# A change to a kernel

A Trainium2 kernel in raw Bass. Each change is traced through the code before it is run; then its result is given, and at the end why.

## The inputs

The reference program's inputs, by name, type and shape:

~~~text
x: float32 [128, 32, 256]
ctx_1024: float32 [128, 257, 256]
L0_xattn_Wq: float32 [256, 256]
L0_xattn_bq: float32 [256]
L0_xattn_Wk: float32 [256, 256]
L0_xattn_bk: float32 [256]
L0_xattn_Wv: float32 [256, 256]
L0_xattn_bv: float32 [256]
L0_xattn_Wo: float32 [256, 256]
L0_xattn_bo: float32 [256]
L0_attn_in_w: float32 [512, 256]
L0_attn_in_b: float32 [512]
L0_attn_conv_w: float32 [512, 1, 3]
L0_attn_conv_b: float32 [512]
L0_attn_x_proj_w: float32 [80, 512]
L0_attn_x_proj_b: float32 [80]
L0_attn_dt_w: float32 [512, 64]
L0_attn_dt_b: float32 [512]
L0_attn_A_log: float32 [512, 16]
L0_attn_D_param: float32 [512]
L0_attn_out_w: float32 [256, 512]
L0_attn_out_b: float32 [256]
L0_ffn_w_gate: float32 [1024, 256]
L0_ffn_w_up: float32 [1024, 256]
L0_ffn_w_down: float32 [256, 1024]
~~~

## The kernel

This version passes the check below. Parts that the changes do not touch are left out, as marked.

~~~python
import concourse.bass as bass
from concourse import mybir
from contextlib import ExitStack
SEQS, LEN, DIM, KEYS = 128, 32, 256, 257
INNER, STATES, RANK, HIDDEN = 512, 16, 64, 1024
P = 128
BLOCKS = 8
TOK = SEQS * LEN // BLOCKS
BSEQ = SEQS // BLOCKS
GROUPS = TOK // P
GSEQ = P // LEN
HALVES = DIM // P
TILES = INNER // P
KT = HIDDEN // P
CHUNK = 2
CPT = STATES // CHUNK
SLOTS = TILES * CPT
BG = 4
EPS = 1e-5
MAGIC = 12582912.0
SCALE = DIM ** -0.5
XROWS = RANK + STATES
PAIRED = (1, 4, 7)
A, B, C, D, E, F = range(6)
DT_BANK = (D, E, F, D)
CAP = 60.0
RING = 4
LEAD = {"scalar": 1, "gpsimd": 1, "vector": 0, "tensor": -1}
def _agenda():
    post = [(1, "y_last", 0), (2, "out_proj", 0), (3, "out_proj", 1), (3, "x2", 0), (4, "x2", 1), (4, "stats3", 0),
            (5, "norm3", 0), (7, "x_max", 0), (7, "scale_x", 0), (8, "round_x", 0), (8, "x_turn", 0),
            (9, "x_evac", 0)]
    for g in range(GROUPS):
        at = 10 + 4 * g
        post += [(at, "up", 2 * g), (at, "tanh", 2 * g), (at + 1, "gate", 2 * g),
                 (at + 1, "up", 2 * g + 1), (at + 1, "tanh", 2 * g + 1), (at + 2, "gate", 2 * g + 1),
                 (at + 2, "h_max", g), (at + 3, "scale_h", g), (at + 4, "round_h", g), (at + 4, "h_turn", g),
                 (at + 5, "h_evac", g), (at + 6, "down", g), (at + 7, "finish", g)]
    pre = [(1, "stats1", 0), (2, "norm1", 0), (4, "key_bias", 0), (4, "turn1", 0), (5, "evac1", 0),
           (5, "query", 0), (6, "q_evac", 0)]
    for g in range(GROUPS):
        at = 7 + 2 * g
        pre += [(at, "score", g), (at + 1, "s_max", g), (at + 1, "exp", g), (at + 1, "last_key", g),
                (at + 2, "p_turn", g), (at + 2, "p_sum", g), (at + 2, "p_evac", g), (at + 3, "attend", g),
                (at + 3, "z_evac", g), (at + 4, "z_turn", g), (at + 4, "zt_evac", g)]
    pre += [(18, "attn_out", 0), (18, "attn_out", 1), (18, "x1", 0), (19, "x1", 1), (19, "stats2", 0),
            (20, "norm2", 0), (22, "turn2", 0), (22, "evac2", 0)]
    for m, (a, b, c) in enumerate(((22, 23, 23), (23, 23, 24), (24, 24, 25), (24, 25, 25))):
        pre += [(a, "mix_in", m), (b, "h_evac_u", m), (c, "conv", m)]
    pre += [(24, "tanh_u", 0), (25, "silu", 0), (26, "tanh_u", 1), (26, "silu", 1), (27, "x_proj", 0),
            (27, "x_dbl", 0), (28, "dt", 0), (28, "cap", 0), (29, "softplus", 0), (29, "delta", 0),
            (29, "b_load", 0), (29, "b_load", 1), (30, "b_load", 2), (30, "dt", 1), (30, "cap", 1),
            (31, "softplus", 1), (31, "b_load", 3), (31, "delta", 1)]
    return {slot: [("post", p, g) for t, p, g in post if min(t, SLOTS - 1) == slot] +
                  [("pre", p, g) for t, p, g in sorted(pre, key=lambda e: e[0]) if t == slot]
            for slot in range(SLOTS)}
AGENDA = _agenda()
def perceiver_layer(nc, t, out):
    f32, bf16 = mybir.dt.float32, mybir.dt.bfloat16
    ALU, ACT, AX = mybir.AluOpType, mybir.ActivationFunctionType, mybir.AxisListType
    ctx = ExitStack()
    with ctx:
        def sb(name, shape, dt=f32):
            return ctx.enter_context(nc.sbuf_tensor(name, shape, dt))
        per_block = {}
        def sem(name, per):
            s = ctx.enter_context(nc.semaphore(name))
            per_block[id(s)] = (s, per)
            return s
        def reach(eng, s, block, count):
            value = block * per_block[id(s)][1] + count
            if not isinstance(value, int) or value > 0:
                eng.wait_ge(s, value)
        def after(eng, s, block, count):
            if count > 0:
                reach(eng, s, block, count)
        ident = sb("ident", [P, P])
        ident_b = sb("ident_b", [P, P], bf16)
        own_seq = sb("own_seq", [P, GSEQ])
# ... lines 80 to 101 left out
        pw = sb("pw", [P, GROUPS])
        x_in = [sb(f"x_in{i}", [P, GROUPS, DIM]) for i in range(2)]
        res = sb("res", [P, GROUPS, DIM])
        u = [sb(f"u{i}", [P, TILES, TOK]) for i in range(2)]
        delta = sb("delta", [P, TILES, TOK])
        w = sb("w", [P, TILES, TOK])
        brep = sb("brep", [P, STATES, TOK])
        y = sb("y", [P, TILES, TOK])
        decay = [sb(f"decay{i}", [P, CHUNK, BSEQ, LEN]) for i in range(2)]
        state = [sb(f"state{i}", [P, CHUNK, TOK]) for i in range(RING)]
        keys_t = [sb(f"keys_t{i}", [P, GSEQ, HALVES, KEYS]) for i in range(2)]
        keys_n = sb("keys_n", [P, GSEQ, 2, DIM])
        keys_l = sb("keys_l", [GSEQ, DIM])
        xn_t = sb("xn_t", [P, HALVES, TOK])
        q_t = sb("q_t", [P, HALVES, TOK])
        xn = sb("xn", [P, GROUPS, DIM])
        z_t = xn[:, :, :].rearrange("p g d -> p (g d)").rearrange("p (h t) -> p h t", h=HALVES)
        probs = [sb(f"probs{i}", [P, KEYS]) for i in range(2)]
        p_last = sb("p_last", [P, GSEQ])
        p_t = sb("p_t", [P, 2, P])
        pl_t = sb("pl_t", [GSEQ, P])
        z = sb("z", [P, DIM])
        h_pad = [sb(f"h_pad{i}", [P, BSEQ, LEN + 2]) for i in range(2)]
        tanh_u = q_t
        x_dbl = sb("x_dbl", [XROWS, TOK])
        junk = z
        xq_t = sb("xq_t", [P, HALVES, TOK], bf16)
        sg = sb("sg", [P, HIDDEN])
        hid = sb("hid", [P, HIDDEN])
        hq = sb("hq", [P, HIDDEN], bf16)
        xn3 = hid[:, :].rearrange("p (g d) -> p g d", g=GROUPS)
        xq = hq[:, :].rearrange("p (g d) -> p g d", g=GROUPS)
        hq_t = sb("hq_t", [P, KT, P], bf16)
        raw = [sb(f"raw{k}", [P, GROUPS, 6]) for k in range(3)]
        mv = [sb(f"mv{k}", [P, GROUPS, 2]) for k in range(3)]
        ve = [sb(f"ve{k}", [P, GROUPS]) for k in range(3)]
        rstd = [sb(f"rstd{k}", [P, GROUPS]) for k in range(3)]
# ... lines 139 to 149 left out
        hm = sb("hm", [P, GROUPS])
        ht = sb("ht", [P, GROUPS])
        hr = sb("hr", [P, GROUPS])
        sh = sb("sh", [P, GROUPS])
        beta = sb("beta", [P, GROUPS])
        wait_v = sb("wait_v", [P, 1])
        wait_p = sb("wait_p", [P, 1])
        hs = sb("hs", [P, GROUPS])
        hs127 = sb("hs127", [P, GROUPS])
        acc = ctx.enter_context(nc.psum_tensor("acc", [P, 2, TOK], f32))
        bank = ctx.enter_context(nc.psum_tensor("bank", [P, 6, TOK], f32))
        turned = bank[:, C, :].bitcast(bf16)
        stage = brep[:, :, :].rearrange("p n t -> p (n t)")
# ... lines 163 to 179 left out
        prep_p = sem("prep_p", 0)
# ... lines 181 to 191 left out
        rstd_ready = [sem(f"rstd_ready{k}", 1) for k in range(3)]
        xn_ready = [sem(f"xn_ready{k}", GROUPS) for k in range(3)]
# ... lines 194 to 204 left out
        probs_ready = sem("probs_ready", GROUPS)
        rsum_ready = sem("rsum_ready", GROUPS)
        p_last_ready = sem("p_last_ready", GROUPS)
        p_turned = sem("p_turned", GROUPS)
# ... lines 209 to 226 left out
        delta_ready = sem("delta_ready", TILES)
        w_done = sem("w_done", TILES)
        decay_ready = sem("decay_ready", SLOTS)
        input_ready = sem("input_ready", SLOTS)
        scan_done = sem("scan_done", SLOTS)
# ... lines 232 to 249 left out
        hid_ready = sem("hid_ready", 2 * GROUPS)
# ... lines 251 to 260 left out
        block = ctx.enter_context(nc.Block())
        def slots(engine, j, pre, scan, post):
            for slot in range(SLOTS):
                at = slot + LEAD[engine]
                if at < 0 and post:
                    yield "chunk", j - 2, at + SLOTS
                if 0 <= at < SLOTS and scan:
                    yield "chunk", j - 1, at
                if at >= SLOTS and pre:
                    yield "chunk", j, at - SLOTS
                for stage, part, g in AGENDA[slot]:
                    if stage == "post" and post:
                        yield part, j - 2, g
                    if stage == "pre" and pre:
                        yield part, j, g
        def phases(phase, eng):
            phase(0, 0, True, False, False)
            phase(1, 1, True, True, False)
            with eng.Fori(1, BLOCKS // 2) as i:
                phase(2 * i, 0, True, True, True)
                phase(2 * i + 1, 1, True, True, True)
            phase(BLOCKS, 0, False, True, True)
            phase(BLOCKS + 1, 1, False, False, True)
        @block.sync
        def _(sp):
            sp.dma_start(ident[:, :], t["ident"]).then_inc(w_loaded, 16)
            sp.dma_start(own_seq[:, :], t["own_seq"]).then_inc(w_loaded, 16)
            sp.dma_start(wq_s, t["Wq"]).then_inc(w_loaded, 16)
            sp.dma_start(wk_s, t["Wk"]).then_inc(w_loaded, 16)
            sp.dma_start(wv_s, t["Wv"]).then_inc(w_loaded, 16)
            sp.dma_start(o_w[:, :, :], t["WoT"]).then_inc(w_loaded, 16)
            for i, n in enumerate(("bq", "bk", "bv")):
                sp.dma_start(bias_s[:, i, :], t[n]).then_inc(w_loaded, 16)
            sp.dma_start(vo_row[:, :], t["bo"].partition_broadcast(P)).then_inc(w_loaded, 16)
            sp.dma_start(ob_row[:, :], t["out_b"].partition_broadcast(P)).then_inc(w_loaded, 16)
            sp.dma_start(in_w[:, :, :], t["in_wT"]).then_inc(w_loaded, 16)
            sp.dma_start(xp_w[:, :, :], t["x_proj_wT"]).then_inc(w_loaded, 16)
            sp.dma_start(dt_w[:, :], t["dt_wT"]).then_inc(w_loaded, 16)
            sp.dma_start(out_w[:, :, :], t["out_wT"]).then_inc(w_loaded, 16)
            sp.dma_start(cols[:, 0:7, :], t["cols"]).then_inc(w_loaded, 16)
            sp.dma_start(neg_a[:, :, :], t["A_log"]).then_inc(w_loaded, 16)
            sp.dma_start(xp_b[:, :], t["x_proj_b"]).then_inc(w_loaded, 16)
            sp.dma_start(ffn_f[0], t["w_gateT"]).then_inc(f_loaded, 16)
            sp.dma_start(ffn_f[1], t["w_upT"]).then_inc(f_loaded, 16)
            sp.dma_start(ffn_f[2], t["w_downT0"]).then_inc(f_loaded, 16)
            sp.dma_start(ffn_f[3], t["w_downT1"]).then_inc(f_loaded, 16)
            def phase(j, par, pre, scan, post):
                def load_keys_t(g):
                    reach(sp, scores_done, j, g - 1)
                    sp.dma_start(keys_t[g % 2][:, :, :, :], t["keys_t"][j * GROUPS + g])\
                        .then_inc(keys_t_loaded[g % 2], 16)
                def load_keys_n(g):
                    reach(sp, z_done, j, g)
                    sp.dma_start(keys_n[:, :, :, :], t["keys_n"][j * GROUPS + g]).then_inc(keys_n_loaded, 16)
                    sp.dma_start(keys_l[:, :], t["keys_l"][j * GROUPS + g]).then_inc(keys_n_loaded, 16)
                if pre:
                    reach(sp, x1_stored, j - 2, 16)
                    sp.dma_start(x_in[par][:, :, :], t["x"][j]).then_inc(x_loaded, 16)
                if pre:
                    load_keys_t(0)
                    load_keys_t(1)
                    load_keys_n(0)
                    load_keys_t(2)
                    load_keys_n(1)
                    load_keys_t(3)
                    load_keys_n(2)
                    load_keys_n(3)
                    reach(sp, res_biased[1], j, 1)
                    sp.dma_start(t["x1_scratch"][j], x_in[par][:, :, :]).then_inc(x1_stored, 16)
                    reach(sp, x_dbl_ready, j, 1)
                    reach(sp, b_loaded[BG - 1], j - 1, 16)
                    sp.dma_start(t["b_scratch"], x_dbl[RANK:XROWS, :]).then_inc(b_stored, 16)
                if post:
                    reach(sp, out_ready, j - 2, GROUPS)
                    sp.dma_start(out[j - 2], res[:, :, :]).then_inc(out_stored, 16)
                    reach(sp, out_stored, j - 2, 16)
                if scan:
                    reach(sp, x1_stored, j - 1, 16)
                    sp.dma_start(res[:, :, :], t["x1_scratch"][j - 1]).then_inc(res_loaded, 16)
            phases(phase, sp)
            sp.wait_ge(out_stored, 16 * BLOCKS)
            sp.wait_ge(x1_stored, 16 * BLOCKS)
            sp.wait_ge(b_stored, 16 * BLOCKS)
        @block.gpsimd
        def _(pool):
            nc.gpsimd.memset(ones, 1.0).then_inc(prep_p, 1)
            nc.gpsimd.memset(eps4[:, :], EPS).then_inc(prep_p, 1)
            nc.gpsimd.memset(magic[:, :], MAGIC).then_inc(prep_p, 1)
            nc.gpsimd.memset(pw[:, :], -0.5).then_inc(prep_p, 1)
            for i in range(2):
                nc.gpsimd.memset(h_pad[i][:, :, :], 0.0).then_inc(prep_p, 1)
                nc.gpsimd.memset(decay[i][:, :, :, :], 0.0).then_inc(prep_p, 1)
            pool.wait_ge(prep_p, 8)
            pool.wait_ge(w_ready, 1)
            def norm(k, block_, src, dst):
                reach(pool, moments_ready[k], block_, GROUPS)
                nc.gpsimd.tensor_tensor(ve[k][:, :], mv[k][:, :, 1], eps4[:, :], ALU.add).then_inc(var_ready[k], 1)
                reach(pool, var_ready[k], block_, 1)
                nc.gpsimd.tensor_tensor(rstd[k][:, :], ve[k][:, :], pw[:, :], ALU.pow).then_inc(rstd_ready[k], 1)
                reach(pool, rstd_ready[k], block_, 1)
                nc.gpsimd.tensor_tensor(wait_p[:, :], pw[:, 0:1], pw[:, 0:1], ALU.add)
                for g in range(GROUPS):
                    nc.gpsimd.tensor_scalar(dst[:, g, :], src[:, g, :], mv[k][:, g, 0:1], rstd[k][:, g:g + 1],
                                            ALU.subtract, ALU.mult).then_inc(xn_ready[k], 1)
            def add_row(k, block_, x, row):
                nc.gpsimd.tensor_tensor(x[:, :, :], x[:, :, :], row[:, :].unsqueeze(1).to_broadcast((P, GROUPS, DIM)),
                                        ALU.add).then_inc(res_biased[k], 1)
            def phase(j, par, pre, scan, post):
                for part, b, g in slots("gpsimd", j, pre, scan, post):
                    if part == "chunk":
                        m, c = divmod(g, CPT)
                        if c == 0:
                            reach(pool, w_done, b, m + 1)
                        if m == 0:
                            reach(pool, b_loaded[c * CHUNK * BG // STATES], b, 16)
                        reach(pool, summed, b, g - RING + 1)
                        nc.gpsimd.tensor_tensor(
                            state[g % RING][:, :, :],
                            w[:, m, :].unsqueeze(1).to_broadcast((P, CHUNK, TOK)),
                            brep[:, c * CHUNK:(c + 1) * CHUNK, :], ALU.mult).then_inc(input_ready, 1)
                    elif part == "norm3":
                        norm(2, b, res, xn3)
                    elif part == "norm1":
                        norm(0, b, x_in[par], xn)
                        reach(pool, xn_ready[0], b, GROUPS)
                        add_row(0, b, x_in[par], vo_row)
                    elif part == "norm2":
                        norm(1, b, x_in[par], xn)
                        reach(pool, xn_ready[1], b, GROUPS)
                        add_row(1, b, x_in[par], ob_row)
                    elif part == "last_key":
                        reach(pool, probs_ready, b, g + 1)
                        if g >= 1:
                            reach(pool, p_turned, b, g)
                        nc.gpsimd.tensor_tensor(p_last[:, :], own_seq[:, :],
                                                probs[g % 2][:, KEYS - 1:KEYS].to_broadcast((P, GSEQ)),
                                                ALU.mult).then_inc(p_last_ready, 1)
            phases(phase, pool)
        @block.scalar
        def _(act):
            act.wait_ge(w_loaded, 16 * 18)
            nc.scalar.activation(neg_a[:, :, :], neg_a[:, :, :], ACT.Exp).then_inc(prep_a, 1)
            act.wait_ge(prep_a, 1)
            nc.scalar.activation(neg_a[:, :, :], neg_a[:, :, :], ACT.Copy, scale=-1.0).then_inc(prep_a, 1)
            act.wait_ge(w_ready, 1)
            act.wait_ge(prep_p, 8)
            def phase(j, par, pre, scan, post):
                for part, b, g in slots("scalar", j, pre, scan, post):
                    if part == "chunk":
                        m, c = divmod(g, CPT)
                        if c == 0:
                            reach(act, delta_ready, b, m + 1)
                        reach(act, scan_done, b, g - 1)
                        d = delta[:, m, :].rearrange("p (q l) -> p q l", l=LEN)[:, :, 1:LEN]
                        for i in range(CHUNK):
                            n = c * CHUNK + i
                            last = nc.scalar.activation(decay[g % 2][:, i, :, 1:LEN], d, ACT.Exp,
                                                        scale=neg_a[:, m, n:n + 1])
                        last.then_inc(decay_ready, 1)
                    elif part == "scale_x":
                        reach(act, alphas_ready, b, 3)
                        for i in range(GROUPS):
                            nc.scalar.activation(xn3[:, i, :], xn3[:, i, :], ACT.Identity, bias=magic[:, 0:1],
                                                 scale=sx[:, i:i + 1]).then_inc(x_scaled, 1)
                    elif part == "x_evac":
                        reach(act, xq_turned, b, 1)
                        nc.scalar.activation(xq_t[:, :, :].rearrange("p h t -> p (h t)"), turned,
                                             ACT.Copy).then_inc(xq_t_ready, 1)
                    elif part == "tanh":
                        reach(act, gate_done, b, g + 1)
                        after(act, hid_ready, b, g - 1)
                        nc.scalar.activation(sg[:, g % 2 * TOK:(g % 2 + 1) * TOK], bank[:, A, :], ACT.Tanh,
                                             scale=ag[:, g // 2:g // 2 + 1]).then_inc(gate_tanh, 1)
                    elif part == "scale_h":
                        reach(act, hscale_ready, b, g + 1)
                        nc.scalar.activation(hid[:, :], hid[:, :], ACT.Identity, bias=magic[:, 0:1],
                                             scale=sh[:, g:g + 1]).then_inc(h_scaled, 1)
                    elif part == "h_evac":
# ... lines 439 to 453 left out
                    elif part == "exp":
# ... lines 455 to 458 left out
                        nc.scalar.activation(probs[g % 2][:, :], bank[:, D, 0:KEYS], ACT.Exp,
                                             bias=ebias[:, g:g + 1], scale=SCALE,
                                             accum_out=esum[:, g:g + 1]).then_inc(probs_ready, 1)
                    elif part == "p_evac":
                        reach(act, p_turned, b, g + 1)
# ... lines 464 to 507 left out
                    elif part == "softplus":
                        lo, hi = (0, 3) if g == 0 else (3, 4)
                        reach(act, capped, b, hi)
                        nc.scalar.activation(w[:, lo:hi, :], w[:, lo:hi, :], ACT.Exp).then_inc(exp_done, 1)
                        reach(act, exp_done, b, g + 1)
                        nc.scalar.activation(w[:, lo:hi, :], w[:, lo:hi, :], ACT.Ln, bias=1.0).then_inc(log_ready, 1)
            phases(phase, act)
        @block.vector
        def _(dve):
            link_count = [0]
            def link(ins):
                link_count[0] += 1
                ins.then_inc(prep_v, 1)
                dve.wait_ge(prep_v, link_count[0])
            dve.wait_ge(w_loaded, 16 * 18)
            dve.wait_ge(prep_p, 8)
            nc.vector.tensor_copy(ident_b[:, :], ident[:, :])
            for i in range(2):
                nc.vector.tensor_scalar(bk_rep[:, i, :], ones, bias_s[:, 1, i:i + 1], None, ALU.mult)
                nc.vector.tensor_scalar(bv_rep[:, i, :], ones, bias_s[:, 2, i:i + 1], None, ALU.mult)
            link(nc.vector.tensor_tensor(cols[:, TAP_B, :], cols[:, TAP1, :], cols[:, IN_B, :], ALU.mult))
            link(nc.vector.tensor_tensor(cols[:, TAP_B, :], cols[:, TAP_B, :], cols[:, CONV_B, :], ALU.add))
# ... lines 530 to 550 left out
            for i, q, n in parts:
                link(nc.vector.tensor_scalar(ffn_f[i], ffn_f[i], inv_s[:, n:n + 1], MAGIC, ALU.mult, ALU.add))
                link(nc.vector.tensor_scalar(ffn_f[i], ffn_f[i], MAGIC, 1.0, ALU.subtract, ALU.min))
                link(nc.vector.tensor_scalar(q, ffn_f[i], -1.0, None, ALU.max))
            nc.vector.tensor_scalar(ffn_s[:, :], ffn_s[:, :], 1.0 / 127.0, None, ALU.mult).then_inc(w_ready, 1)
            dve.wait_ge(w_ready, 1)
            dve.wait_ge(prep_a, 2)
            def phase(j, par, pre, scan, post):
                def stats(k, block_, x):
                    for i in range(GROUPS):
                        nc.vector.bn_stats(raw[k][:, i, :], x[:, i, :]).then_inc(stats_done[k], 1)
                    reach(dve, stats_done[k], block_, GROUPS)
                    nc.vector.memset(wait_v[:, :], 0.0)
                    for i in range(GROUPS):
                        nc.vector.bn_aggr(mv[k][:, i, :], raw[k][:, i, :]).then_inc(moments_ready[k], 1)
                for part, b, g in slots("vector", j, pre, scan, post):
                    if part == "chunk":
                        m, c = divmod(g, CPT)
                        reach(dve, decay_ready, b, g + 1)
                        reach(dve, input_ready, b, g + 1)
                        st = state[g % RING][:, :, :]
                        flat = st.rearrange("p c t -> p (c t)")
                        nc.vector.tensor_tensor_scan(flat, decay[g % 2][:, :, :, :].rearrange("p c q l -> p (c q l)"),
                                                     flat, 0.0, ALU.mult, ALU.add).then_inc(scan_done, 1)
                        if c in PAIRED:
                            reach(dve, scan_done, b, g + 1)
                            nc.vector.tensor_tensor(st[:, 0, :], st[:, 0, :], st[:, 1, :], ALU.add).then_inc(paired, 1)
                        if c == 1 and m:
                            done = m - 1
                            reach(dve, summed, b, (done + 1) * CPT)
                            reach(dve, mixed, b - 1, 2)
                            nc.vector.scalar_tensor_tensor(y[:, done, :], u[1 - par][:, done, :],
                                                           cols[:, D_SKIP, done:done + 1], acc[:, done % 2, :],
                                                           ALU.mult, ALU.add).then_inc(y_ready, 1)
                    elif part == "x2":
                        reach(dve, mixed, b, g + 1)
                        if g == 0:
                            reach(dve, res_loaded, b, 16)
                        r = res[:, 2 * g:2 * g + 2, :].rearrange("p g d -> p (g d)")
                        nc.vector.tensor_tensor(r, bank[:, A + g, :], r, ALU.add).then_inc(x2_ready, 1)
                    elif part == "stats3":
                        reach(dve, x2_ready, b, 2)
                        stats(2, b, res)
                    elif part == "x_max":
                        reach(dve, xn_ready[2], b, GROUPS)
                        nc.vector.tensor_reduce(amx[:, :], xn3[:, :, :], AX.X, ALU.max, apply_absolute_value=True)\
                            .then_inc(xmax_done, 1)
                        reach(dve, xmax_done, b, 1)
                        nc.vector.tensor_scalar(amx[:, :], amx[:, :], 1e-5, None, ALU.max).then_inc(xclip_done, 1)
                        reach(dve, xclip_done, b, 1)
# ... lines 601 to 605 left out
                        reach(dve, xinv_done, b, 1)
                        nc.vector.tensor_scalar(sx[:, :], iax[:, :], 127.0, None, ALU.mult).then_inc(alphas_ready, 1)
                        reach(dve, alphas_ready, b, 2)
                        nc.vector.tensor_tensor(hs[:, :], ag[:, :], au[:, :], ALU.mult).then_inc(alphas_ready, 1)
                        nc.vector.scalar_tensor_tensor(hs127[:, :], ag[:, :], 127.0, au[:, :], ALU.mult, ALU.mult)\
                            .then_inc(alphas_ready, 1)
                        reach(dve, alphas_ready, b, 5)
                    elif part == "round_x":
                        reach(dve, x_scaled, b, GROUPS)
                        nc.vector.tensor_scalar(xq[:, :, :], xn3[:, :, :], MAGIC, 127.0, ALU.subtract, ALU.min)\
                            .then_inc(xq_ready, 1)
                    elif part == "gate":
                        reach(dve, gate_tanh, b, g + 1)
                        half = slice(g % 2 * TOK, (g % 2 + 1) * TOK)
                        nc.vector.scalar_tensor_tensor(sg[:, half], sg[:, half], 1.0, bank[:, A, :],
                                                       ALU.add, ALU.mult).then_inc(gated, 1)
                        reach(dve, gated, b, g + 1)
                        reach(dve, up_done, b, g + 1)
                        after(dve, hq_ready, b, g // 2)
                        nc.vector.tensor_tensor(hid[:, half], sg[:, half], bank[:, B, :], ALU.mult)\
                            .then_inc(hid_ready, 1)
                    elif part == "h_max":
                        reach(dve, hid_ready, b, 2 * g + 2)
                        nc.vector.tensor_reduce(hm[:, g:g + 1], hid[:, :], AX.X, ALU.max, apply_absolute_value=True)\
                            .then_inc(hmax_done, 1)
                        reach(dve, hmax_done, b, g + 1)
                        nc.vector.tensor_scalar(ht[:, g:g + 1], hm[:, g:g + 1], hs[:, g:g + 1], 1e-5,
                                                ALU.mult, ALU.max).then_inc(hclip_done, 1)
                        reach(dve, hclip_done, b, g + 1)
                        nc.vector.reciprocal(hr[:, g:g + 1], ht[:, g:g + 1]).then_inc(hinv_done, 1)
# ... lines 636 to 638 left out
                        nc.vector.tensor_scalar(sh[:, g:g + 1], hr[:, g:g + 1], hs127[:, g:g + 1], None,
                                                ALU.mult).then_inc(hscale_ready, 1)
                    elif part == "round_h":
                        reach(dve, h_scaled, b, g + 1)
# ... lines 643 to 645 left out
                    elif part == "finish":
                        reach(dve, down_done, b, g + 1)
                        reach(dve, beta_ready, b, g + 1)
                        nc.vector.scalar_tensor_tensor(res[:, g, :], bank[:, C, 0:DIM], beta[:, g:g + 1],
                                                       res[:, g, :], ALU.mult, ALU.add).then_inc(out_ready, 1)
                    elif part == "y_last":
                        reach(dve, summed, b, SLOTS)
                        nc.vector.scalar_tensor_tensor(y[:, TILES - 1, :], u[par][:, TILES - 1, :],
                                                       cols[:, D_SKIP, TILES - 1:TILES], acc[:, 1, :],
                                                       ALU.mult, ALU.add).then_inc(y_ready, 1)
                    elif part == "stats1":
                        reach(dve, x_loaded, b, 16)
                        stats(0, b, x_in[par])
                    elif part == "stats2":
                        reach(dve, x1_ready, b, 2)
                        stats(1, b, x_in[par])
                    elif part == "key_bias":
                        reach(dve, xn_ready[0], b, GROUPS)
                        for i in range(GROUPS):
                            reach(dve, kb_part, b, i)
                            nc.vector.scalar_tensor_tensor(junk[:, :], xn[:, i, :], 1.0, kb_row[:, :],
                                                           ALU.mult, ALU.mult, accum_out=kb[:, i:i + 1])\
                                .then_inc(kb_part, 1)
# ... lines 669 to 672 left out
                    elif part == "s_max":
# ... lines 674 to 679 left out
                            .then_inc(nmax_done, 1)
                        reach(dve, nmax_done, b, g + 1)
                        nc.vector.scalar_tensor_tensor(ebias[:, one], kb[:, one], SCALE, nmx[:, one],
                                                       ALU.mult, ALU.add).then_inc(ebias_ready, 1)
                    elif part == "p_sum":
                        reach(dve, probs_ready, b, g + 1)
                        nc.vector.reciprocal(rsum[:, g:g + 1], esum[:, g:g + 1]).then_inc(rsum_ready, 1)
                    elif part == "x1":
                        reach(dve, attn_done, b, g + 1)
                        if g == 0:
                            reach(dve, res_biased[0], b, 1)
                        r = x_in[par][:, 2 * g:2 * g + 2, :].rearrange("p g d -> p (g d)")
                        nc.vector.tensor_tensor(r, bank[:, D + g, :], r, ALU.add).then_inc(x1_ready, 1)
                    elif part == "conv":
                        ug = u[par][:, g, :].rearrange("p (q l) -> p q l", l=LEN)
                        reach(dve, h_ready, b, g + 1)
                        for i, (tap, at) in enumerate(((TAP0, 0), (TAP2, 2))):
                            reach(dve, conv_done, b, 2 * g + i)
                            nc.vector.scalar_tensor_tensor(ug, h_pad[g % 2][:, :, at:at + LEN], cols[:, tap, g:g + 1],
                                                           ug, ALU.mult, ALU.add).then_inc(conv_done, 1)
                    elif part == "silu":
                        reach(dve, tanh_done, b, g + 1)
                        uh = u[par][:, 2 * g:2 * g + 2, :].rearrange("p m t -> p (m t)")
                        nc.vector.scalar_tensor_tensor(uh, tanh_u[:, :, :].rearrange("p m t -> p (m t)"), 1.0, uh,
                                                       ALU.add, ALU.mult).then_inc(u_ready, 1)
                    elif part == "cap":
                        lo, hi = (0, 3) if g == 0 else (3, 4)
                        for m in range(lo, hi):
                            reach(dve, dt_done, b, m + 1)
                            reach(dve, input_ready, b - 1, (m + 1) * CPT)
                            nc.vector.tensor_scalar(w[:, m, :], bank[:, DT_BANK[m], :], cols[:, DT_B, m:m + 1],
                                                    CAP, ALU.add, ALU.min).then_inc(capped, 1)
                    elif part == "delta":
                        lo, hi = (0, 3) if g == 0 else (3, 4)
                        reach(dve, log_ready, b, g + 1)
                        for m in range(lo, hi):
                            reach(dve, decay_ready, b - 1, (m + 1) * CPT)
                            nc.vector.scalar_tensor_tensor(delta[:, m, :], bank[:, DT_BANK[m], :],
                                                           cols[:, DT_B, m:m + 1], w[:, m, :],
                                                           ALU.add, ALU.max).then_inc(delta_ready, 1)
                        for m in range(lo, hi):
                            reach(dve, delta_ready, b, m + 1)
                            nc.vector.tensor_tensor(w[:, m, :], delta[:, m, :], u[par][:, m, :], ALU.mult)\
                                .then_inc(w_done, 1)
            phases(phase, dve)
        @block.tensor
        def _(pe):
            def mm(o, l, r, first=True, last=True):
                return nc.tensor.matmul(o, l, r, start=first, stop=last)
            pe.wait_ge(w_loaded, 16 * 18)
# ... lines 730 to 747 left out
            pe.wait_ge(w_ready, 1)
            def phase(j, par, pre, scan, post):
                for part, b, g in slots("tensor", j, pre, scan, post):
                    if part == "chunk":
# ... lines 752 to 830 left out
                    elif part == "p_turn":
# ... lines 832 to 834 left out
                        for k in range(2):
                            nc.tensor.transpose(bank[:, E, k * P:(k + 1) * P], probs[g % 2][:, k * P:(k + 1) * P],
                                                ident[:, :])
                        mm(bank[0:GSEQ, E, 2 * P:3 * P], p_last[:, :], ident[:, :]).then_inc(p_turned, 1)
                    elif part == "attend":
                        reach(pe, p_t_ready, b, g + 1)
# ... lines 841 to 893 left out
    def rows(m, parts):
        return m.reshape(parts, P, -1).transpose(1, 0, 2)
    def col(v):
        return v.reshape(TILES, P).T
    conv = a["L0_attn_conv_w"].reshape(INNER, 3)
    own = (np.arange(P)[:, None] // LEN == np.arange(GSEQ)[None, :]).astype(np.float32)
    down = rows(a["L0_ffn_w_down"].T, KT)
# ... lines 901 to 923 left out
def kernel(**inputs):
# ... lines 925 to 930 left out
    t = {k: nc.dram_tensor(f"in_{k}", v.shape, mybir.dt.from_np(v.dtype), kind="ExternalInput").ap()
         for k, v in laid.items()}
    t["x1_scratch"] = nc.dram_tensor("x1_scratch", (BLOCKS, P, GROUPS, DIM), f32).ap()
    t["b_scratch"] = nc.dram_tensor("b_scratch", (STATES, TOK), f32).ap()
    out = nc.dram_tensor("out", (BLOCKS, P, GROUPS, DIM), f32, kind="ExternalOutput").ap()
# ... lines 936 to 939 left out
~~~

## The check

Each version is built for the chip and then run in the instruction-level simulator with its race detector on. The run must end, and the outputs must be finite and agree with the reference within bounds. A version can fail by a data race, a semaphore race, a deadlock, NaN or inf, wrong values, a read of memory that it has not written, or a refusal by the build. The simulator fills memory that was never written with NaN and refuses most reads of bytes that still belong to an earlier tile.

## Change 1, to the kernel above

~~~diff
--- before.py
+++ after.py
@@ -20,40 +20,39 @@
 MAGIC = 12582912.0
 SCALE = DIM ** -0.5
 XROWS = RANK + STATES
-PAIRED = (1, 4, 7)
+PAIRED = (0, 2, 3, 5, 6)
 A, B, C, D, E, F = range(6)
 DT_BANK = (D, E, F, D)
 CAP = 60.0
 RING = 4
 LEAD = {"scalar": 1, "gpsimd": 1, "vector": 0, "tensor": -1}
+POST = [
+    ("y_last", [1]), ("out_proj", [2, 3]), ("x2", [3, 4]), ("stats3", [4]), ("rstd3", [5]), ("xn3", [5]),
+    ("x_max", [6]), ("scale_x", [7]), ("round_x", [8]), ("x_turn", [8]), ("x_evac", [9]),
+    ("up", [10, 12, 14, 16, 18, 20, 22, 24]), ("tanh", [11, 13, 15, 17, 19, 21, 23, 25]),
+    ("round_h", [15, 19, 23, 27]), ("gate", [11, 13, 15, 17, 19, 21, 23, 25]), ("h_max", [13, 17, 21, 25]), ("scale_h", [14, 18, 22, 26]),
+    ("h_turn", [16, 20, 24, 28]), ("h_evac", [17, 21, 25, 29]),
+    ("down", [18, 22, 26, 30]), ("finish", [19, 23, 27, 31]),
+]
+PRE = [
+    ("stats1", [1]), ("rstd1", [2]), ("xn1", [2]), ("key_bias", [3]), ("turn1", [3]), ("evac1", [4]),
+    ("query", [5]), ("q_evac", [6]), ("score", [7, 9, 11, 13]), ("s_max", [8, 10, 12, 14]),
+    ("exp", [8, 10, 12, 14]), ("p_sum", [9, 11, 13, 15]), ("p_turn", [9, 11, 13, 15]),
+    ("p_evac", [10, 12, 14, 16]), ("attend", [11, 13, 15, 17]), ("z_evac", [11, 13, 15, 17]),
+    ("z_turn", [12, 14, 16, 18]), ("zt_evac", [12, 14, 16, 18]), ("attn_out", [19, 19]), ("x1", [19, 19]),
+    ("stats2", [20]), ("rstd2", [21]), ("xn2", [21]), ("turn2", [22]), ("evac2", [22]),
+    ("mix_in", [23, 23, 24, 25]), ("h_evac_u", [23, 24, 25, 26]), ("conv", [24, 24, 25, 26]),
+    ("tanh_u", [25, 26]), ("silu", [25, 26]), ("x_proj", [27]), ("x_dbl", [27]), ("dt", [28, 30]),
+    ("cap", [28, 30]), ("softplus", [29, 31]), ("delta", [29, 31]), ("times_u", [29, 31]),
+    ("b_load", [29, 29, 30, 31]),
+]
 def _agenda():
-    post = [(1, "y_last", 0), (2, "out_proj", 0), (3, "out_proj", 1), (3, "x2", 0), (4, "x2", 1), (4, "stats3", 0),
-            (5, "norm3", 0), (7, "x_max", 0), (7, "scale_x", 0), (8, "round_x", 0), (8, "x_turn", 0),
-            (9, "x_evac", 0)]
-    for g in range(GROUPS):
-        at = 10 + 4 * g
-        post += [(at, "up", 2 * g), (at, "tanh", 2 * g), (at + 1, "gate", 2 * g),
-                 (at + 1, "up", 2 * g + 1), (at + 1, "tanh", 2 * g + 1), (at + 2, "gate", 2 * g + 1),
-                 (at + 2, "h_max", g), (at + 3, "scale_h", g), (at + 4, "round_h", g), (at + 4, "h_turn", g),
-                 (at + 5, "h_evac", g), (at + 6, "down", g), (at + 7, "finish", g)]
-    pre = [(1, "stats1", 0), (2, "norm1", 0), (4, "key_bias", 0), (4, "turn1", 0), (5, "evac1", 0),
-           (5, "query", 0), (6, "q_evac", 0)]
-    for g in range(GROUPS):
-        at = 7 + 2 * g
-        pre += [(at, "score", g), (at + 1, "s_max", g), (at + 1, "exp", g), (at + 1, "last_key", g),
-                (at + 2, "p_turn", g), (at + 2, "p_sum", g), (at + 2, "p_evac", g), (at + 3, "attend", g),
-                (at + 3, "z_evac", g), (at + 4, "z_turn", g), (at + 4, "zt_evac", g)]
-    pre += [(18, "attn_out", 0), (18, "attn_out", 1), (18, "x1", 0), (19, "x1", 1), (19, "stats2", 0),
-            (20, "norm2", 0), (22, "turn2", 0), (22, "evac2", 0)]
-    for m, (a, b, c) in enumerate(((22, 23, 23), (23, 23, 24), (24, 24, 25), (24, 25, 25))):
-        pre += [(a, "mix_in", m), (b, "h_evac_u", m), (c, "conv", m)]
-    pre += [(24, "tanh_u", 0), (25, "silu", 0), (26, "tanh_u", 1), (26, "silu", 1), (27, "x_proj", 0),
-            (27, "x_dbl", 0), (28, "dt", 0), (28, "cap", 0), (29, "softplus", 0), (29, "delta", 0),
-            (29, "b_load", 0), (29, "b_load", 1), (30, "b_load", 2), (30, "dt", 1), (30, "cap", 1),
-            (31, "softplus", 1), (31, "b_load", 3), (31, "delta", 1)]
-    return {slot: [("post", p, g) for t, p, g in post if min(t, SLOTS - 1) == slot] +
-                  [("pre", p, g) for t, p, g in sorted(pre, key=lambda e: e[0]) if t == slot]
-            for slot in range(SLOTS)}
+    found = {slot: [] for slot in range(SLOTS)}
+    for stage, parts in (("post", POST), ("pre", PRE)):
+        for slot in range(SLOTS):
+            for part, at in parts:
+                found[slot] += [(stage, part, g) for g, when in enumerate(at) if when == slot]
+    return found
 AGENDA = _agenda()
 def perceiver_layer(nc, t, out):
     f32, bf16 = mybir.dt.float32, mybir.dt.bfloat16
@@ -107,7 +106,7 @@
         w = sb("w", [P, TILES, TOK])
         brep = sb("brep", [P, STATES, TOK])
         y = sb("y", [P, TILES, TOK])
-        decay = [sb(f"decay{i}", [P, CHUNK, BSEQ, LEN]) for i in range(2)]
+        decay = [sb(f"decay{i}", [P, CHUNK, BSEQ, LEN]) for i in range(3)]
         state = [sb(f"state{i}", [P, CHUNK, TOK]) for i in range(RING)]
         keys_t = [sb(f"keys_t{i}", [P, GSEQ, HALVES, KEYS]) for i in range(2)]
         keys_n = sb("keys_n", [P, GSEQ, 2, DIM])
@@ -126,7 +125,7 @@
         x_dbl = sb("x_dbl", [XROWS, TOK])
         junk = z
         xq_t = sb("xq_t", [P, HALVES, TOK], bf16)
-        sg = sb("sg", [P, HIDDEN])
+        sg = sb("sg", [P, TOK])
         hid = sb("hid", [P, HIDDEN])
         hq = sb("hq", [P, HIDDEN], bf16)
         xn3 = hid[:, :].rearrange("p (g d) -> p g d", g=GROUPS)
@@ -153,7 +152,6 @@
         sh = sb("sh", [P, GROUPS])
         beta = sb("beta", [P, GROUPS])
         wait_v = sb("wait_v", [P, 1])
-        wait_p = sb("wait_p", [P, 1])
         hs = sb("hs", [P, GROUPS])
         hs127 = sb("hs127", [P, GROUPS])
         acc = ctx.enter_context(nc.psum_tensor("acc", [P, 2, TOK], f32))
@@ -349,19 +347,15 @@
             nc.gpsimd.memset(pw[:, :], -0.5).then_inc(prep_p, 1)
             for i in range(2):
                 nc.gpsimd.memset(h_pad[i][:, :, :], 0.0).then_inc(prep_p, 1)
+            for i in range(3):
                 nc.gpsimd.memset(decay[i][:, :, :, :], 0.0).then_inc(prep_p, 1)
-            pool.wait_ge(prep_p, 8)
+            pool.wait_ge(prep_p, 9)
             pool.wait_ge(w_ready, 1)
-            def norm(k, block_, src, dst):
+            def rsqrt(k, block_):
                 reach(pool, moments_ready[k], block_, GROUPS)
                 nc.gpsimd.tensor_tensor(ve[k][:, :], mv[k][:, :, 1], eps4[:, :], ALU.add).then_inc(var_ready[k], 1)
                 reach(pool, var_ready[k], block_, 1)
                 nc.gpsimd.tensor_tensor(rstd[k][:, :], ve[k][:, :], pw[:, :], ALU.pow).then_inc(rstd_ready[k], 1)
-                reach(pool, rstd_ready[k], block_, 1)
-                nc.gpsimd.tensor_tensor(wait_p[:, :], pw[:, 0:1], pw[:, 0:1], ALU.add)
-                for g in range(GROUPS):
-                    nc.gpsimd.tensor_scalar(dst[:, g, :], src[:, g, :], mv[k][:, g, 0:1], rstd[k][:, g:g + 1],
-                                            ALU.subtract, ALU.mult).then_inc(xn_ready[k], 1)
             def add_row(k, block_, x, row):
                 nc.gpsimd.tensor_tensor(x[:, :, :], x[:, :, :], row[:, :].unsqueeze(1).to_broadcast((P, GROUPS, DIM)),
                                         ALU.add).then_inc(res_biased[k], 1)
@@ -378,23 +372,23 @@
                             state[g % RING][:, :, :],
                             w[:, m, :].unsqueeze(1).to_broadcast((P, CHUNK, TOK)),
                             brep[:, c * CHUNK:(c + 1) * CHUNK, :], ALU.mult).then_inc(input_ready, 1)
-                    elif part == "norm3":
-                        norm(2, b, res, xn3)
-                    elif part == "norm1":
-                        norm(0, b, x_in[par], xn)
+                    elif part == "rstd3":
+                        rsqrt(2, b)
+                    elif part == "rstd1":
+                        rsqrt(0, b)
+                    elif part == "rstd2":
+                        rsqrt(1, b)
+                    elif part == "evac1":
                         reach(pool, xn_ready[0], b, GROUPS)
                         add_row(0, b, x_in[par], vo_row)
-                    elif part == "norm2":
-                        norm(1, b, x_in[par], xn)
+                    elif part == "evac2":
                         reach(pool, xn_ready[1], b, GROUPS)
                         add_row(1, b, x_in[par], ob_row)
-                    elif part == "last_key":
-                        reach(pool, probs_ready, b, g + 1)
-                        if g >= 1:
-                            reach(pool, p_turned, b, g)
-                        nc.gpsimd.tensor_tensor(p_last[:, :], own_seq[:, :],
-                                                probs[g % 2][:, KEYS - 1:KEYS].to_broadcast((P, GSEQ)),
-                                                ALU.mult).then_inc(p_last_ready, 1)
+                    elif part == "times_u":
+                        for m in ((0, 1, 2) if g == 0 else (3,)):
+                            reach(pool, delta_ready, b, m + 1)
+                            nc.gpsimd.tensor_tensor(w[:, m, :], delta[:, m, :], u[par][:, m, :], ALU.mult)\
+                                .then_inc(w_done, 1)
             phases(phase, pool)
         @block.scalar
         def _(act):
@@ -403,18 +397,18 @@
             act.wait_ge(prep_a, 1)
             nc.scalar.activation(neg_a[:, :, :], neg_a[:, :, :], ACT.Copy, scale=-1.0).then_inc(prep_a, 1)
             act.wait_ge(w_ready, 1)
-            act.wait_ge(prep_p, 8)
+            act.wait_ge(prep_p, 9)
             def phase(j, par, pre, scan, post):
                 for part, b, g in slots("scalar", j, pre, scan, post):
                     if part == "chunk":
                         m, c = divmod(g, CPT)
                         if c == 0:
                             reach(act, delta_ready, b, m + 1)
-                        reach(act, scan_done, b, g - 1)
+                        reach(act, scan_done, b, g - 2 if g >= 2 else g - 1)
                         d = delta[:, m, :].rearrange("p (q l) -> p q l", l=LEN)[:, :, 1:LEN]
                         for i in range(CHUNK):
                             n = c * CHUNK + i
-                            last = nc.scalar.activation(decay[g % 2][:, i, :, 1:LEN], d, ACT.Exp,
+                            last = nc.scalar.activation(decay[g % 3][:, i, :, 1:LEN], d, ACT.Exp,
                                                         scale=neg_a[:, m, n:n + 1])
                         last.then_inc(decay_ready, 1)
                     elif part == "scale_x":
@@ -428,8 +422,8 @@
                                              ACT.Copy).then_inc(xq_t_ready, 1)
                     elif part == "tanh":
                         reach(act, gate_done, b, g + 1)
-                        after(act, hid_ready, b, g - 1)
-                        nc.scalar.activation(sg[:, g % 2 * TOK:(g % 2 + 1) * TOK], bank[:, A, :], ACT.Tanh,
+                        after(act, hid_ready, b, g)
+                        nc.scalar.activation(sg[:, :], bank[:, A, :], ACT.Tanh,
                                              scale=ag[:, g // 2:g // 2 + 1]).then_inc(gate_tanh, 1)
                     elif part == "scale_h":
                         reach(act, hscale_ready, b, g + 1)
@@ -520,7 +514,7 @@
                 ins.then_inc(prep_v, 1)
                 dve.wait_ge(prep_v, link_count[0])
             dve.wait_ge(w_loaded, 16 * 18)
-            dve.wait_ge(prep_p, 8)
+            dve.wait_ge(prep_p, 9)
             nc.vector.tensor_copy(ident_b[:, :], ident[:, :])
             for i in range(2):
                 nc.vector.tensor_scalar(bk_rep[:, i, :], ones, bias_s[:, 1, i:i + 1], None, ALU.mult)
@@ -563,6 +557,11 @@
                     nc.vector.memset(wait_v[:, :], 0.0)
                     for i in range(GROUPS):
                         nc.vector.bn_aggr(mv[k][:, i, :], raw[k][:, i, :]).then_inc(moments_ready[k], 1)
+                def normed(k, block_, x, to):
+                    reach(dve, rstd_ready[k], block_, 1)
+                    for i in range(GROUPS):
+                        nc.vector.tensor_scalar(to[:, i, :], x[:, i, :], mv[k][:, i, 0:1], rstd[k][:, i:i + 1],
+                                                ALU.subtract, ALU.mult).then_inc(xn_ready[k], 1)
                 for part, b, g in slots("vector", j, pre, scan, post):
                     if part == "chunk":
                         m, c = divmod(g, CPT)
@@ -570,7 +569,7 @@
                         reach(dve, input_ready, b, g + 1)
                         st = state[g % RING][:, :, :]
                         flat = st.rearrange("p c t -> p (c t)")
-                        nc.vector.tensor_tensor_scan(flat, decay[g % 2][:, :, :, :].rearrange("p c q l -> p (c q l)"),
+                        nc.vector.tensor_tensor_scan(flat, decay[g % 3][:, :, :, :].rearrange("p c q l -> p (c q l)"),
                                                      flat, 0.0, ALU.mult, ALU.add).then_inc(scan_done, 1)
                         if c in PAIRED:
                             reach(dve, scan_done, b, g + 1)
@@ -591,6 +590,8 @@
                     elif part == "stats3":
                         reach(dve, x2_ready, b, 2)
                         stats(2, b, res)
+                    elif part == "xn3":
+                        normed(2, b, res, xn3)
                     elif part == "x_max":
                         reach(dve, xn_ready[2], b, GROUPS)
                         nc.vector.tensor_reduce(amx[:, :], xn3[:, :, :], AX.X, ALU.max, apply_absolute_value=True)\
@@ -617,12 +618,12 @@
                     elif part == "gate":
                         reach(dve, gate_tanh, b, g + 1)
                         half = slice(g % 2 * TOK, (g % 2 + 1) * TOK)
-                        nc.vector.scalar_tensor_tensor(sg[:, half], sg[:, half], 1.0, bank[:, A, :],
+                        nc.vector.scalar_tensor_tensor(sg[:, :], sg[:, :], 1.0, bank[:, A, :],
                                                        ALU.add, ALU.mult).then_inc(gated, 1)
                         reach(dve, gated, b, g + 1)
                         reach(dve, up_done, b, g + 1)
                         after(dve, hq_ready, b, g // 2)
-                        nc.vector.tensor_tensor(hid[:, half], sg[:, half], bank[:, B, :], ALU.mult)\
+                        nc.vector.tensor_tensor(hid[:, half], sg[:, :], bank[:, B, :], ALU.mult)\
                             .then_inc(hid_ready, 1)
                     elif part == "h_max":
                         reach(dve, hid_ready, b, 2 * g + 2)
@@ -659,6 +660,10 @@
                     elif part == "stats2":
                         reach(dve, x1_ready, b, 2)
                         stats(1, b, x_in[par])
+                    elif part == "xn1":
+                        normed(0, b, x_in[par], xn)
+                    elif part == "xn2":
+                        normed(1, b, x_in[par], xn)
                     elif part == "key_bias":
                         reach(dve, xn_ready[0], b, GROUPS)
                         for i in range(GROUPS):
@@ -683,6 +688,11 @@
                                                        ALU.mult, ALU.add).then_inc(ebias_ready, 1)
                     elif part == "p_sum":
                         reach(dve, probs_ready, b, g + 1)
+                        if g >= 1:
+                            reach(dve, p_turned, b, g)
+                        nc.vector.tensor_tensor(p_last[:, :], own_seq[:, :],
+                                                probs[g % 2][:, KEYS - 1:KEYS].to_broadcast((P, GSEQ)),
+                                                ALU.mult).then_inc(p_last_ready, 1)
                         nc.vector.reciprocal(rsum[:, g:g + 1], esum[:, g:g + 1]).then_inc(rsum_ready, 1)
                     elif part == "x1":
                         reach(dve, attn_done, b, g + 1)
@@ -717,10 +727,6 @@
                             nc.vector.scalar_tensor_tensor(delta[:, m, :], bank[:, DT_BANK[m], :],
                                                            cols[:, DT_B, m:m + 1], w[:, m, :],
                                                            ALU.add, ALU.max).then_inc(delta_ready, 1)
-                        for m in range(lo, hi):
-                            reach(dve, delta_ready, b, m + 1)
-                            nc.vector.tensor_tensor(w[:, m, :], delta[:, m, :], u[par][:, m, :], ALU.mult)\
-                                .then_inc(w_done, 1)
             phases(phase, dve)
         @block.tensor
         def _(pe):
~~~

### Trace

1. The diff in order.
   - `PAIRED` goes from (1,4,7) to (0,2,3,5,6).
   - `_agenda` is rebuilt from the `POST`/`PRE` tables.
   - `decay` gets three buffers, and `sg` shrinks to `[P, TOK]`.
   - `wait_p` goes, and `prep_p` waits become 9.
   - Pool `norm` splits into `rsqrt` on Pool and `normed` on DVE (`xn_ready`).
   - The row adds move to `evac1`/`evac2`.
   - `p_last` moves to DVE `p_sum`.
   - `w = delta*u` moves to Pool `times_u` (`w_done`).
   - The ACT chunk wait becomes `g-2`, with index `g % 3`.
   - `tanh` waits on `hid_ready` count `g`.

2. Set-up count. Four constants, two `h_pad` and three `decay` memsets make 4+2+3 = 9. Pool, ACT and DVE wait for 9, so column 0 of `decay[2]` is zeroed before any scan. PE's set-up lines are left out.

3. Does the three-way ring survive the block edge, given 32 % 3 = 2? `reach` adds 32b.
   - g=0 waits 32b-1, so scan 30 of the last block is done; that scan last used `decay[0]`.
   - g=1 waits 32b, so scan 31, last user of `decay[1]`, is done.
   - g=2 waits 32b; `decay[2]` was last read by chunk 29.
   - g=3 waits 32b+1, and chunk 0 used `decay[0]`.
   - g=17 waits for 15 scans, covering chunk 14; g=31 waits for 29, covering chunk 28.

   Both sides use `g % 3`. The conditional `g - 2 if g >= 2 else g - 1` is exactly what the edge needs.

4. Space. `decay` adds 2·512·4 = 4096 B, `sg` gives back 2048 and `wait_p` 4. Growth is about 2 KiB. Weight allocations are left out, so no total can be formed. Some risk stays.

5. `normed` on DVE. It waits `rstd_ready[k]`, and Pool raised that only after `moments_ready[k]` reached 4, so both `mv` and `rstd` have landed. The Trainium skill warns that DVE's DRAIN does not make a pointer scalar fresh; here the semaphore does. Does writing `xn` overrun a PE reader?
   - Before xn1, the last block's `turn2` read `xn`. DVE has since waited `h_ready` in `conv`, which follows from that block's mixing.
   - Before xn2, `attn_out` read `z_t`, which aliases `xn`; `x1` waited `attn_done`.
   - For xn3, which aliases `hid`, the last `finish` waited `down_done`, after hq was produced by `round_h`.

   The orders hold.

6. Row adds. Pool `evac1` waits `xn_ready[0]` for 4, so DVE's reads of `x_in` are complete; `x1` later waits `res_biased[0]`. `evac2` waits `xn_ready[1]`, and the store waits `res_biased[1]`. No other printed access sits between.

7. `times_u`. Pool waits `delta_ready` m+1, so DVE has read `w[:, m]` and written `delta`. Is `u` complete, since `u_ready` is not waited here? `delta` uses the dt result, which comes through x_proj from both silu halves, and DVE waits `dt_done` first. PE's own waits are left out. Old chunk reads of `w` are covered by `cap`: `reach(dve, input_ready, b - 1, (m + 1) * CPT)`. The next overwrite of `delta` comes after that same cap wait, which follows Pool's use of the product. Pool-to-Pool reading is guarded by `reach(pool, w_done, b, m + 1)`. Both SBUF inputs start at partition 0.

8. Can Pool lock up at the block end?
   - Slot 29: chunk 30, then times_u 0, which needs DVE delta 0 in slot 29. That needs ACT softplus 0 in slot 29 and decay 24.
   - Slot 30: chunk 31 is issued; DVE cap 1 waits for input 32, which this satisfies.
   - Slot 31: `at` is 32, so chunk 0 of the new block comes before times_u 1. It needs `w_done` 1, raised in slot 29, not the product still to come.

   Then times_u 1 needs delta 1, whose decay 32 was issued by ACT in slot 30. No cycle.

9. `p_last`. DVE slot 9 waits `probs_ready` 1 from ACT slot 8. For g≥1 it waits `p_turned` g, so PE has consumed the old value. For g=0 the last block's `attn_done` wait covers it. PE's p_turn comes in slot 9. `own_seq` was loaded under the 18·16 wait.

10. Attention order on PE: slot 9 score 1, p_turn 0; slot 11 score 2, p_turn 1, attend 0; slot 12 z_turn 0; slot 13 score 3, p_turn 2, attend 1. ACT slot 10 does exp 1, then p_evac 0. If p_turn 1 waits for p_evac 0, that is earlier. attend 0 comes after p_turn 1, where formerly it came before; the p_turn waits are partly left out, so a wait there on z work of g=0 would stall. SP order: keys_t(3) follows keys_n(1), which needs `z_done` 1 from slot 11, and score 3 runs in slot 13. That is in time.

11. FFN order. DVE gate 2 in slot 15 waits `hq_ready` 1. Is round_h 0 behind it? `round_h` stands before `gate` in `POST`, and its slot is also 15, so it is issued first; its scale is ACT slot 14. Slot 19 repeats this with round_h 1, gate 4, finish 0. In slot 13 gate 1 precedes h_max 0. finish 3 in slot 31 precedes the next phase's x2 in slot 3, and SP stores `out` and reloads `res` between them.

12. Single `sg`. tanh 1 waits `hid_ready` 1, so gate 0's second read is complete; tanh 7 waits 7. For tanh 0 the count is 0 and is skipped. Its `gate_done` wait descends from xq, rounded on DVE after h_max 3 waited for all eight hid writes of the last block. DVE multiplies `sg[:, :]` of 512 columns with 512 of bank B into a 512-column half. Shapes match, with one PSUM input each.

13. Mixer tail. Slot 24: ACT evacuates h 1, DVE runs conv 0 and 1. Slot 25: h 2, tanh_u 0; conv 2, silu 0. Slot 26: h 3, tanh_u 1; conv 3, silu 1. Each producer is ahead on its queue. dt 1 in slot 30 reuses bank D after delta 0 in slot 29.

14. `PAIRED`. DVE waits its own scan before pairing and raises `paired` 20 times per block in place of 12. The declaration's multiplier and PE's matmul choice are left out; nothing printed fixes either at 12.

15. Weighing. No printed line gives a fault. The riskiest new access is Pool's write of `w` beside the previous scan, closed by cap's `input_ready` wait and by `delta_ready`. Residual risk lies in the unseen PE waits and the 2 KiB of growth. The forecast is that the version runs to the end with matching values.

Verdict before the run: it passes the check (chance of passing: 80 in 100).

### Result

The version passed the check.

## Why change 1 passed

A near version deadlocked:

~~~text
DeadlockException: Deadlock detected!
simulate(): machine quiescent with 30 timeline(s) still parked — deadlock:
  core 0 I-1035: parked on SemWait { wait: SyncWait { sync_type: semaphore, id: 135, ant_name: Some("turned_done1"), wait_mode: sem_ge_imm, wait_value: Some(1), wait_reg: None }, receive_overhead_ns: 8 }
  core 0 I-2391: parked on SemWait { wait: SyncWait { sync_type: semaphore, id: 158, ant_name: Some("x1_ready"), wait_mode: sem_ge_imm, wait_value: Some(2), wait_reg: None }, receive_overhead_ns: 7 }
[cut]
~~~

From that version to this one:

~~~diff
--- before.py
+++ after.py
@@ -31,6 +31,6 @@
     ("x_max", [6]), ("scale_x", [7]), ("round_x", [8]), ("x_turn", [8]), ("x_evac", [9]),
     ("up", [10, 12, 14, 16, 18, 20, 22, 24]), ("tanh", [11, 13, 15, 17, 19, 21, 23, 25]),
-    ("gate", [11, 13, 15, 17, 19, 21, 23, 25]), ("h_max", [13, 17, 21, 25]), ("scale_h", [14, 18, 22, 26]),
-    ("round_h", [15, 19, 23, 27]), ("h_turn", [16, 20, 24, 28]), ("h_evac", [17, 21, 25, 29]),
+    ("round_h", [15, 19, 23, 27]), ("gate", [11, 13, 15, 17, 19, 21, 23, 25]), ("h_max", [13, 17, 21, 25]), ("scale_h", [14, 18, 22, 26]),
+    ("h_turn", [16, 20, 24, 28]), ("h_evac", [17, 21, 25, 29]),
     ("down", [18, 22, 26, 30]), ("finish", [19, 23, 27, 31]),
 ]
@@ -40,8 +40,8 @@
     ("exp", [8, 10, 12, 14]), ("p_sum", [9, 11, 13, 15]), ("p_turn", [9, 11, 13, 15]),
     ("p_evac", [10, 12, 14, 16]), ("attend", [11, 13, 15, 17]), ("z_evac", [11, 13, 15, 17]),
-    ("z_turn", [12, 14, 16, 18]), ("zt_evac", [12, 14, 16, 18]), ("attn_out", [19, 19]), ("x1", [19, 20]),
+    ("z_turn", [12, 14, 16, 18]), ("zt_evac", [12, 14, 16, 18]), ("attn_out", [19, 19]), ("x1", [19, 19]),
     ("stats2", [20]), ("rstd2", [21]), ("xn2", [21]), ("turn2", [22]), ("evac2", [22]),
     ("mix_in", [23, 23, 24, 25]), ("h_evac_u", [23, 24, 25, 26]), ("conv", [24, 24, 25, 26]),
-    ("tanh_u", [25, 26]), ("silu", [25, 27]), ("x_proj", [27]), ("x_dbl", [27]), ("dt", [28, 30]),
+    ("tanh_u", [25, 26]), ("silu", [25, 26]), ("x_proj", [27]), ("x_dbl", [27]), ("dt", [28, 30]),
     ("cap", [28, 30]), ("softplus", [29, 31]), ("delta", [29, 31]), ("times_u", [29, 31]),
     ("b_load", [29, 29, 30, 31]),
@@ -51,6 +51,6 @@
     for stage, parts in (("post", POST), ("pre", PRE)):
         for slot in range(SLOTS):
-            for g in range(2 * GROUPS):
-                found[slot] += [(stage, part, g) for part, at in parts if g < len(at) and at[g] == slot]
+            for part, at in parts:
+                found[slot] += [(stage, part, g) for g, when in enumerate(at) if when == slot]
     return found
 AGENDA = _agenda()
~~~

The easiest place to break is the order of DVE parts inside one slot. In this version `("x1", [19, 19])` puts both halves ahead of `("stats2", [20])`. The builder's `for part, at in parts:` also emits each slot in table order, where `x1` stands before `stats2`. So `reach(dve, x1_ready, b, 2)` waits only on work already issued on the same queue. `x1` waits on `attn_done`, and `attn_out` is in slot 19 on PE.

The near version had `("x1", [19, 20])` and looped `for g in range(2 * GROUPS):` outside the parts. In slot 20 it emitted `stats2` with g 0, then `x1` with g 1. DVE stopped before the instruction that makes the second `x1_ready` increment. I-2391, parked on `x1_ready` with value 2, is that wait. The `turned_done1` wait of 1 is likely downstream: its consumer needs a transpose that needs normalised data DVE never made.

The rule comes from the code: a wait that stands ahead of its own producer on one in-order queue cannot be met. By the code, either edit alone removes this inversion; neither was run alone.

The trace in hindsight. The forecast was right. Steps 8 and 11 decided it by testing queue order: Pool chunk 0 before `times_u` 1, and `round_h` 0 ahead of gate 2 in slot 15. The one pair that the near run exposes, `x1` before `stats2`, was never placed in its slots; step 5 only used the `attn_done` wait of `x1`. Steps 4, 10, 13 and 14 rested partly on left-out lines: the space total, PE and ACT waits, and the `paired` multiplier. The pass settles those doubts for the build and the simulator, as it does the ring of three `decay` buffers in step 3. It settles nothing about the chip.

To carry over. When a change rebuilds a slot schedule, list for each in-order engine the parts of every slot in emitted order, and check that each same-engine producer, such as both halves of `x1`, comes before the part that waits for its full count.
